# A change to a kernel

A Trainium2 kernel in raw Bass. Each change is traced through the code before it is run; then its result is given, and at the end why.

## The inputs

From the reference program:

~~~python
kernel_name = 'mk_conv_seq_d2_conv_nchw192_914bc8'
~~~

The reference program's inputs, by name, type and shape:

~~~text
x: float32 [8, 192, 64, 64]
L0_conv_ln_w: float32 [192]
L0_conv_ln_b: float32 [192]
L0_conv_in_proj_w: float32 [384, 192]
L0_conv_conv_w: float32 [192, 1, 3, 3]
L0_conv_conv_b: float32 [192]
L0_conv_x_proj_w: float32 [4, 20, 192]
L0_conv_dt_proj_w: float32 [4, 192, 12]
L0_conv_dt_proj_b: float32 [4, 192]
L0_conv_A_log: float32 [4, 192, 4]
L0_conv_Ds: float32 [4, 192]
L0_conv_out_norm_w: float32 [192]
L0_conv_out_norm_b: float32 [192]
L0_conv_out_proj_w: float32 [192, 192]
L1_conv_g_w: float32 [96, 192]
L1_conv_g_b: float32 [96]
L1_conv_theta_w: float32 [96, 192]
L1_conv_theta_b: float32 [96]
L1_conv_phi_w: float32 [96, 192]
L1_conv_phi_b: float32 [96]
L1_conv_W_w: float32 [192, 96]
L1_conv_W_b: float32 [192]
~~~

## The kernel

This version passes the check below. Parts that the changes do not touch are left out, as marked.

~~~python
from contextlib import ExitStack
import numpy as np
import concourse.bass as bass
from concourse import mybir
F32 = mybir.dt.float32
F32R = mybir.dt.float32r
ALU = mybir.AluOpType
ACT = mybir.ActivationFunctionType
AX = mybir.AxisListType
B, C, HH, WW = 8, 192, 64, 64
L = HH * WW
P = 128
R = C - P
NS, RANK, K = 4, 12, 4
O = 96
T = 512
NCH = L // T
RPC = T // WW
NX = RANK + 2 * NS
NT = NS + NS // 2
NP = NT // 2
LO = 32
ORDER = (0, 2, 1, 3)
EV = 2 * NCH
STORE = (3, 5, 7, 9, 11, 13, 14, 15)
ONE = NX + 2 * NS
PW = WW + 2
G = K * NCH
MT = L // P
MP = MT // 2
NU = 4 * NCH
ALOG_MAX = 85.0
V_LNW, V_LNB, V_CB, V_DS, V_ONW, V_ONB, V_WB = 0, 2, 4, 6, 14, 16, 18
V_A, V_TAP, V_TB, V_PB, NV = 20, 44, 62, 63, 64
def build(nc, nb, x, vec, w_in, w_x, w_dt, sel, fold, ident, w_out, w_att, gb, w_w, out):
    xr = x.rearrange("b c h w -> b c (h w)")
    outr = out.rearrange("b c h w -> b c (h w)")
    ctx = ExitStack()
    with ctx:
        def sb(name, shape, dt=F32, where=ctx):
            return where.enter_context(nc.sbuf_tensor(name, shape, dt))
        def sem(name):
            return ctx.enter_context(nc.semaphore(name))
        pad0 = sb("pad0", [P, PW * PW])
# ... lines 45 to 47 left out
            ycol = sb("ycol", [P, L], where=at_pad1)
        pad1 = sb("pad1", [P, PW * PW])
# ... lines 50 to 60 left out
        yn = sb("yn", [O, T], where=aty)
# ... lines 62 to 70 left out
        vecs = sb("vecs", [P, NV])
# ... lines 72 to 89 left out
        wa1 = sb("wa1", [P, 3 * O])
        ww = sb("ww", [O, C])
        padi = [pad0[:, :].rearrange("p (h w) -> p h w", w=PW), pad1[:, :].rearrange("p (h w) -> p h w", w=PW)]
        Y = [pad0, gate[:, 1]]
        def chunk(t, c, order, lo=0, hi=P):
            if order == 0:
                return t[lo:hi, bass.ds(c * T, T)].rearrange("p (a b) -> p a b", b=WW)
            return t[lo:hi, 0:L].rearrange("p (h w) -> p w h", w=WW)[:, bass.ds(c * RPC, RPC), :]
        def flat(ap):
            return ap.rearrange("p (a b) -> p a b", b=WW)
# ... lines 100 to 104 left out
        nb_ = sb("nb", [P, T], where=vx)
# ... lines 106 to 111 left out
        fa = sb("fa", [P, 2, T], where=vx)
# ... lines 113 to 118 left out
        na = sb("na", [P, T], where=lnx)
# ... lines 120 to 139 left out
        ps = ctx.enter_context(nc.psum_tensor("ps", [P, 8, T], F32))
        rden = nc.dram_tensor("rden", [T], F32, kind="Internal").ap()
        ct = nc.dram_tensor("ct", [4 * NS, L], F32, kind="Internal").ap()
        rows = [nc.dram_tensor(f"rows{i}", [NS, T], F32, kind="Internal").ap() for i in range(2)]
# ... lines 144 to 147 left out
        def barrier(eng, b, n):
            eng.sem_inc(mark, 1)
            eng.drain().then_inc(stage_done, 1)
            eng.wait_ge(stage_done, b * (5 * stages) + (5 * (n + 1) + 5))
            eng.sem_inc(mark, 1)
        S = {n: sem(n) for n in (
# ... lines 154 to 166 left out
        LOADS = [(vecs[:, :], vec), (foldw[:, R:P], fold), (eye[:, :], ident), (wo0[:, R:C], w_out[0:P, 0:P]), (wo0[:, 0:R], w_out[0:P, P:C]),
# ... lines 168 to 187 left out
        NL = 16 * len(LOADS)
        def run_chunks(eng, b, body):
            def place(at):
                if not 0 <= at < G:
                    return None
                k, n = ORDER[at // NCH], at % NCH
                return k, n if k < 2 else NCH - 1 - n
            for at in range(G):
                body(at, at % 2, b * G + at, place(at - 1), place(at), place(at + 1), place(at + 2))
        def run_project(eng, step, early=None):
            step(0, 0, "np")
            step(1, 1, "np")
            step(2, 0, "npc")
            with eng.Fori(0, (NCH - 4) // 2) as cc:
                for e in range(2):
                    step(cc * 2 + (3 + e), (3 + e) % 2, "npcu")
            step(NCH - 1, 1, "pcu")
            for n, which in ((0, "cu"), (1, "cu"), (2, "u")):
                if early:
                    early(n)
                step(NCH + n, n % 2, which)
        def run_mix(eng, step):
            step(-1, 1, "n")
            step(0, 0, "np")
            with eng.Fori(0, (NCH - 4) // 2) as cc:
                for e in range(2):
                    step(cc * 2 + (1 + e), (1 + e) % 2, "np")
            step(NCH - 3, 1, "np")
            step(NCH - 2, 0, "np")
            step(NCH - 1, 1, "p")
        def run_attend(eng, attend):
            attend(0, 0, False, True)
            with eng.Fori(0, (NCH - 2) // 2) as cc:
                for e in range(2):
                    attend(cc * 2 + (1 + e), (1 + e) % 2, True, True)
            attend(NCH - 1, 1, True, False)
        TOPS = [0] + [2] * 4 + [3] * 8 + [0] * 3
        FIRST_TOP = [sum(TOPS[:m]) for m in range(MP)]
        assert sum(TOPS) == NU
        LAG = 2
        DEN_AT, RB_AT, WY_AT, WR_AT = 5, 8, 10, 12
        @block.sync
        def _(sp):
# ... lines 231 to 235 left out
            def load(im, i, c, q):
                sp.wait_ge(S["x_free"], i + 1)
                sl = bass.ds(c * T, T)
                sp.dma_start(xa[:, q, :], xr[im, 0:P, sl]).then_inc(S[f"x_loaded{q}"], 16)
                sp.dma_start(xb[0:R, q, :], xr[im, P:C, sl]).then_inc(S[f"x_loaded{q}"], 16)
            for q in range(2):
                load(0, q, q, q)
            with sp.Fori(0, nb) as b:
                sp.wait_ge(S["out_stored"], b * (32 * NCH) + 32)
                sp.sem_inc(mark, 1)
                with sp.Fori(1, NCH // 2) as cc:
# ... lines 247 to 250 left out
                def body(at, par, g, before, now, nxt, after):
# ... lines 252 to 255 left out
                    else:
                        if at == EV:
                            sp.wait_ge(S["xs_ready"], b * NCH + NCH)
                        m = LO + 16 * (k // 2) + RANK
                        src = xsf[m:m + NS, bass.ds(c * T, T)]
                    sp.wait_ge(S["dbu_ready"], g * NP + 1)
                    sp.dma_start(rows[par], src).then_inc(S["rows_saved"], 16)
# ... lines 263 to 265 left out
                    for half in range(2):
                        part = rows[par].rearrange("(e w) t -> w e t", w=2)[half:half + 1].to_broadcast([R, 2, T])
                        sp.dma_start(bs[par][half * R:half * R + R, 2, :, :], part).then_inc(S[f"b_loaded{par}"], 16)
                    if at in STORE:
                        sp.wait_ge(S["xlo_ready"], b * EV + (at + 2))
# ... lines 271 to 276 left out
                            sp.wait_ge(S["c_stored1"], b * (32 * 7) + 32 * 7)
                        sp.wait_ge(S["cbc_ready"], g * NP + 1)
                        for m, row in ((0, RANK + NS), (2 * NS, R + RANK + NS)):
                            m += NS * (k // 2)
                            src = ct[m:m + NS, :].rearrange("r (h w) -> r h w", w=WW)[:, :, c * RPC:(c + 1) * RPC]
                            dst = xhl[par][row:row + NS, :].bitcast(F32).rearrange("p (h w) -> p h w", w=RPC)
                            sp.dma_start(dst, src).then_inc(S[f"c_loaded{par}"], 16)
                run_chunks(sp, b, body)
                barrier(sp, b, 0)
                with sp.Fori(0, NCH // 2) as cc:
                    for q in range(2):
                        load(b, (b * 2 + 1) * NCH + cc * 2 + q, cc * 2 + q, q)
                for q in range(2):
                    load((b + 1) % nb, (b * 2 + 2) * NCH + q, q, q)
                def store(c):
                    sp.wait_ge(S["fin_ready"], (b * NCH + c) * 2 + 4)
                    sl = bass.ds(c * T, T)
                    sp.dma_start(outr[b, 0:P, sl], fa[:, 0, :]).then_inc(S["out_stored"], 16)
                    sp.dma_start(outr[b, P:C, sl], fa[0:R, 1, :]).then_inc(S["out_stored"], 16)
                def attend(c, par, before, nxt):
                    i = b * NCH + c
                    d = b * (NCH - 1) + c
                    if before:
                        sp.wait_ge(S["yraw_ready"], i + 1)
                        sp.dma_start(dcol[:, :], yraw[O:O + 1, :].rearrange("o (p j) -> o p j", j=4)).then_inc(S["den_loaded"], 16)
                        sp.wait_ge(S["rden_ready"], i)
                        sp.dma_start(rden.rearrange("(p j) -> p j", j=4), rcol[:, :]).then_inc(S["den_saved"], 16)
                        sp.wait_ge(S["den_saved"], d * 16)
                        sp.dma_start(rdb[:, :], rden.unsqueeze(0).to_broadcast([O, T])).then_inc(S["rb_loaded"], 16)
                        store(c - 1)
                    if nxt:
                        sp.wait_ge(S["nmx_ready"], i + 2)
                        for t in range(4):
                            sp.dma_start(thc[1 - par][0][O:O + 1, t * P:(t + 1) * P].bitcast(F32), nmr[:, t:t + 1].bitcast(F32))\
                                .then_inc(S["shift_loaded"], 16)
                run_attend(sp, attend)
                store(NCH - 1)
            sp.wait_ge(S["out_stored"], nb * (32 * NCH) + 32)
            for q in range(2):
                sp.wait_ge(S[f"x_loaded{q}"], nb * (32 * NCH) + 32)
        @block.tensor
        def _(pe):
            mm = pe.matmul
            pe.wait_ge(s_load, NL)
            mm(ps[0:1, 0, 0:3 * P], vecs[:, V_LNB:V_LNB + 1], win0[:, :], start=True, stop=False)
            mm(ps[0:1, 0, 0:3 * P], vecs[0:R, V_LNB + 1:V_LNB + 2], win1[0:R, :], start=False, stop=True).then_inc(S["bias_row"], 1)
            barrier(pe, 0, -1)
            def mean_of(bank, a, r, s):
                mm(ps[:, bank, :], avg[:, :], a, start=True, stop=False)
                mm(ps[:, bank, :], avg[:, :], r, start=False, stop=True).then_inc(S[s], 1)
            def first_mean(q, im):
                pe.wait_ge(S[f"x_loaded{q}"], im * (32 * NCH) + 32)
                pe.wait_ge(S["xb_zero"], im + 1)
                mean_of(0, xa[:, q, :], xb[:, q, :], "mean_ready")
            def first_var(im):
                pe.wait_ge(S["sq_ready"], im * (4 * NCH) + 2)
                mean_of(1, sqa[:, :], sqb[:, :], "var_ready")
# ... lines 334 to 338 left out
            with pe.Fori(0, nb) as b:
                def two(bank, part):
                    w0 = slice(part * P, part * P + P)
                    mm(ps[:, bank, :], win0[:, w0], na[:, :], start=True, stop=False)
                    return mm(ps[:, bank, :], win1[:, w0], nb_[:, :], start=False, stop=True)
                def remainder(c):
                    if isinstance(c, int) and c == 0:
                        pe.wait_ge(S["tapw_ready"], b * 19 + 19)
                        pe.sem_inc(mark, 1)
                    pe.wait_ge(S["rem_free"], (b * NCH + c) + 1)
                    for j in range(6):
                        src = padi[1][:, bass.ds(c * RPC + j // 2, RPC), 2 * (j % 2):2 * (j % 2) + WW]
                        m = mm(flat(ps[:, 5, :]), tapw[:, j, :], src, start=(j == 0), stop=(j == 5))
                    m.then_inc(S["rem_ready"], 1)
# ... lines 353 to 373 left out
                def xdbl(k, c, e):
                    pe.wait_ge(S["xlo_ready"], e + 1)
                    w = slice((k // 2) * P, (k // 2) * P + P)
                    mm(ps[:, 0, :], wx0[:, w], u[:, 0, c * T:(c + 1) * T], start=True, stop=False)
                    mm(ps[:, 0, :], wx1[:, w], u[:, 1, c * T:(c + 1) * T], start=False, stop=True)\
                        .then_inc(S["xdbl_ready"], 1)
                def dtproj(k, c, at, g):
                    if at < EV:
                        pe.wait_ge(S["xd_ready"], b * EV + (at + 1))
                    elif at == EV:
                        pe.wait_ge(S["xs_ready"], b * NCH + NCH)
                    pe.wait_ge(S["dt_ready"], g + 1)
                    hi = P if at < EV else R
                    src = xd[:, :] if at < EV else xsf[0:R, c * T:(c + 1) * T]
                    for r in range(2):
                        m = mm(ps[:, 6 + r, :], wdt[0:hi, (2 * k + r) * P:(2 * k + r + 1) * P], src, start=True, stop=True)
                    m.then_inc(S["dtpre_ready"], 1)
                def spread(q, k, c, at, g):
                    pe.wait_ge(S["hc_ready"], g * NP + (q + 3))
                    if q == 0 and at < EV:
                        pe.wait_ge(S["xlo_ready"], b * EV + (at + 2))
                    if q == 0 and at >= EV:
                        pe.wait_ge(S[f"c_loaded{at % 2}"], b * (32 * NCH) + 32 * ((at - EV) // 2 + 1))
                    for e in range(2):
                        j = 2 * q + e
                        src = flat(xhl[at % 2][:, :]) if at < EV else xhl[at % 2][:, :].rearrange("p (h w) -> p w h", w=RPC)
                        m = mm(flat(ps[:, 4 + e, :]), selr[:, j * P:(j + 1) * P], src, start=True, stop=True)
                    m.then_inc(S["cbc_ready"], 1)
                def sum_first(k, c, g):
                    pe.wait_ge(S["y1_added"], g + 1)
                    pe.sem_inc(mark, 1)
                    y = chunk((u[:, 0] if k == 0 else pad0), c, k % 2)
                    mm(flat(ps[:, 1, :]), (skip0 if k == 0 else eye)[:, :], y, start=True, stop=False)
                    pe.wait_ge(S["hc_ready"], g * NP + 4)
                    for e in range(2):
                        m = mm(ps[:, 1, :], eye[:, :], hc[:, 0, e, :], start=False, stop=False)
                    m.then_inc(S["summed"], 1)
                def old_col(c, g):
                    pe.wait_ge(S["y1_added" if g is None else "y0_added"], b * G + (EV + 1) if g is None else g + 1)
                    mm(flat(ps[:, 1, :]), eye[:, :], chunk(pad0, c, 1), start=True, stop=False)
                def add_col(g):
                    pe.wait_ge(S["hc_ready"], g * NP + 4)
                    for e in range(2):
                        m = mm(ps[:, 1, :], eye[:, :], hc[:, 0, e, :], start=False, stop=False)
                    m.then_inc(S["summed"], 1)
                def old_rest_col(c, g):
                    pe.wait_ge(S["y1_added"], g + 1)
                    mm(ps[:, 0, :], eye1[R:P, :], ycol[R:P, c * T:(c + 1) * T], start=True, stop=False)
                def rest_col(k, g):
                    if k == 1:
                        pe.wait_ge(S["y1_added"], g + 1)
                    pe.wait_ge(S["hc_ready"], g * NP + 6)
                    for e in range(2):
                        m = mm(ps[:, 0, :], foldw[:, :], hc[:, 2, e, :], start=(k == 1 and e == 0), stop=(e == 1))
                    m.then_inc(S["summed"], 1)
                def sum_second(g):
                    pe.wait_ge(S["hc_ready"], g * NP + 5)
                    for e in range(2):
                        m = mm(ps[:, 1, :], eye[:, :], hc[:, 1, e, :], start=False, stop=(e == 1))
                    m.then_inc(S["summed"], 1)
                def sum_rest(k, c, g):
                    pe.wait_ge(S["y0_added"], g + 2)
                    y = chunk((u[:, 1] if k == 0 else gate[:, 1]), c, k % 2)
                    mm(flat(ps[:, 1, :]), (skip1 if k == 0 else eye1)[:, :], y, start=True, stop=False)
                    pe.wait_ge(S["hc_ready"], g * NP + 6)
                    for e in range(2):
                        m = mm(ps[:, 1, :], foldw[:, :], hc[:, 2, e, :], start=False, stop=(e == 1))
                    m.then_inc(S["summed"], 1)
# ... lines 442 to 472 left out
                def early(n):
                    if n == 0:
                        pe.wait_ge(S["u_ready"], b * NCH + 2)
                        pe.sem_inc(mark, 1)
                        xdbl(0, 0, b * EV)
                        dtproj(0, 0, 0, g_0)
                    elif n == 1:
                        pe.wait_ge(S["u_ready"], b * NCH + 3)
                        pe.sem_inc(mark, 1)
                        xdbl(0, 1, b * EV + 1)
                run_project(pe, step, early)
                dtproj(0, 1, 1, g_0 + 1)
                pe.wait_ge(S["gate_ready"], b * NCH + (NCH + 1))
                pe.wait_ge(S["rem_free"], b * NCH + (NCH + 1))
                pe.sem_inc(mark, 1)
                spread(0, 0, 0, 0, g_0)
                pe.wait_ge(S["u_ready"], b * NCH + (NCH + 1))
                run_chunks(pe, b, body)
                barrier(pe, b, 0)
                i_0 = b * NCH
                def theta_of(xa_, xb_):
                    mm(ps[0:O, 7, :], wa0[:, 0:O], xa_, start=True, stop=False)
                    mm(ps[0:O, 7, :], wa1[0:R, 0:O], xb_, start=False, stop=True).then_inc(S["theta_ready"], 1)
                def top(j, i, par, t, m, bank):
                    if j == 0:
                        pe.wait_ge(S["thh_ready"], i + 1)
                    pe.wait_ge(S["top_read"], i * NU + (j + 1))
                    mm(ps[:, bank, :], thc[par][0][0:O, t * P:(t + 1) * P], phh[0:O, bass.ds(m * T, T)],
                       start=True, stop=True).then_inc(S["top_ready"], 1)
                def early_top(c, t):
                    m = c - 1
                    if t == 0:
                        pe.wait_ge(S["phh_ready"], i_0 + c)
                        pe.wait_ge(S["thh_ready"], i_0 + 1)
                    pe.wait_ge(S["top_read"], i_0 * NU + m * 4 + (t + 1))
                    mm(ps[:, 6 + t % 2, :], thc[0][0][0:O, t * P:(t + 1) * P], phh[0:O, bass.ds(m * T, T)],
                       start=True, stop=True).then_inc(S["top_ready"], 1)
                def step(c, par, which):
                    i, j = b * NCH + c, b * NCH + (c + 1)
                    n = (b * 2 + 1) * NCH + (c + 1)
                    q = 1 - par
                    if "n" in which:
                        mm(ps[:, 0, :], avg[:, :], pad0[:, bass.ds((c + 1) * T, T)], start=True, stop=False)
                        pe.wait_ge(S["yt_ready"], j + 1)
                        if isinstance(c, int) and c < 0:
# ... lines 518 to 520 left out
                    if "p" in which:
                        pe.wait_ge(S["gated_ready"], i * 2 + 4)
                        for bank, lo, hi in ((2, R, C), (3, 0, P)):
                            mm(ps[:, bank, :], wo0[:, lo:hi], oa[:, :], start=True, stop=False)
                            m = mm(ps[:, bank, :], wo1[:, lo:hi], ob[:, :], start=False, stop=True)
                        m.then_inc(S["mixed"], 1)
                    if "n" in which:
                        pe.wait_ge(S["sq_ready"], n * 2 + 2)
                        mean_of(1, sqa[:, :], sqb[:, :], "var_ready")
                    early = "p" in which and not (isinstance(c, int) and c == 0)
                    if early:
                        early_top(c, 0)
                        early_top(c, 1)
                    if "p" in which:
                        pe.wait_ge(S["x1_ready"], i * 2 + 2)
                        pe.wait_ge(S["phl_ready"], i + 1)
                        mm(ps[:, 4, :], wa0[:, O:O + P], na[:, :], start=True, stop=False)
                        mm(ps[:, 4, :], wa1[:, O:O + P], nb_[:, :], start=False, stop=True)\
                            .then_inc(S["phi_ready"], 1)
                        if not early:
                            theta_of(na[:, :], nb_[0:R, :])
                        pe.wait_ge(S["gtl_ready"], i + 1)
                        for t in range(T // P):
                            dst = ps[:, 5, t * P:t * P + O]
                            mm(dst, na[:, t * P:(t + 1) * P], wa0[:, 2 * O:3 * O], start=True, stop=False)
                            m = mm(dst, nb_[:, t * P:(t + 1) * P], wa1[:, 2 * O:3 * O], start=False, stop=True)
                        m.then_inc(S["gt_ready"], 1)
                    if early:
                        early_top(c, 2)
                        early_top(c, 3)
                run_mix(pe, step)
                def theta(c, i, before):
                    if before:
                        pe.wait_ge(S["fin_ready"], i * 2 - 2)
                    theta_of(pad0[:, bass.ds(c * T, T)], pad1[0:R, bass.ds(c * T, T)])
                def shift(i):
                    pe.wait_ge(S["nmx_ready"], i + 1)
                    for t in range(4):
                        q = mm(ps[O:O + 1, 7, t * P:(t + 1) * P], nmx[:, t:t + 1], eye[:, :], start=True, stop=True)
                    q.then_inc(S["shift_ready"], 1)
                def scores(mp, c, i, par, first):
                    s = i * MP + mp
                    hi, lo = thc[par]
                    early = mp == 0 and first
                    if mp == 0 and not first:
                        pe.wait_ge(S["thl_ready"], i + 1)
                        pe.wait_ge(S["shift_loaded"], b * (64 * (NCH - 1)) + (c * 64 + 64))
                    pe.wait_ge(S["pf_ready"], s + 1)
                    if early:
                        for e in range(2):
                            mm(ps[:, e, :], phh[:, e * P:(e + 1) * P], lo[:, :], start=True, stop=False)
                        shift(i)
                        pe.wait_ge(S["thc_ready"], b + 1)
                    for e in range(2):
                        m = 2 * mp + e
                        dst = ps[:, 2 * (mp % 2) + e, :]
                        kk = phh[:, m * P:(m + 1) * P]
                        mm(dst, kk, hi[:, :], start=not early, stop=False)
                        q = mm(dst, phl[:, m * P:(m + 1) * P], hi[:, :], start=False, stop=early)
                        if not early:
                            q = mm(dst, kk, lo[:, :], start=False, stop=True)
                    q.then_inc(S["st_ready"], 1)
                def weigh(mp, i):
                    s = i * MP + mp
                    pe.wait_ge(S["pl_ready"], s + 3)
                    if mp == 0:
                        pe.wait_ge(S["yraw_ready"], i + 1)
                    for e in range(2):
                        m = 2 * mp + e
                        dst = ps[0:O + 1, 4, :]
                        mm(dst, gth[:, m, :], ph[:, mp % 2, e, :], start=(m == 0), stop=False)
                        mm(dst, gtl[:, m, :], ph[:, mp % 2, e, :], start=False, stop=False)
                        q = mm(dst, gth[:, m, :], pl[:, mp % 2, e, :], start=False, stop=(m == MT - 1))
                    q.then_inc(S["pv_ready"], 1)
                def turn_den(i):
                    pe.wait_ge(S["yraw_ready"], i + 2)
                    for t in range(4):
                        q = mm(ps[:, 7, t:t + 1], yraw[O:O + 1, t * P:(t + 1) * P], eye[O:O + 1, O:O + 1],
                               start=True, stop=True)
                    q.then_inc(S["den_ready"], 1)
                def spread_den(i):
                    pe.wait_ge(S["rden_ready"], i + 1)
                    for t in range(4):
                        q = mm(ps[0:O, 7, t * P:(t + 1) * P], rbt[:, t, :], eye[:, :], start=True, stop=True)
                    q.then_inc(S["rb_ready"], 1)
                def output(i, part, bank=7):
                    if part == 0:
                        pe.wait_ge(S["yn_ready"], i + 2)
                    elif bank == 7:
                        pe.wait_ge(S["fin_ready"], i * 2 + 3)
                    lo, hi = ((0, P), (P, C))[part]
                    mm(ps[0:hi - lo, bank, :], ww[:, lo:hi], yn[:, :], start=True, stop=True).then_inc(S["wy_ready"], 1)
                i_0 = b * NCH
                def attend(c, par, before, nxt):
                    i = i_0 + c
                    for mp in range(MP):
                        scores(mp, c, i, par, not before)
                        if mp == 0 and nxt:
                            theta(c + 1, i + 1, before)
                        blocks = range(FIRST_TOP[mp], FIRST_TOP[mp] + TOPS[mp]) if nxt else ()
                        for j in blocks[:2]:
                            top(j, i + 1, 1 - par, j // (NU // 4), j % (NU // 4), 5 + j % 2)
                        if mp >= LAG:
                            weigh(mp - LAG, i)
                        elif before:
                            weigh(mp - LAG + MP, i - 1)
                        for j in blocks[2:]:
                            top(j, i + 1, 1 - par, j // (NU // 4), j % (NU // 4), 5 + j % 2)
                        if before:
                            if mp == WY_AT:
                                if nxt:
                                    pe.wait_ge(S["thf_ready"], i + 2)
                                output(i - 1, 0)
                            if mp == WR_AT:
                                output(i - 1, 1)
# ... lines 636 to 653 left out
        def _(act):
            A = act.activation
# ... lines 656 to 663 left out
            def squares(n):
                act.wait_ge(S["dev_ready"], n * 2 + 2)
                A(sqa[:, :], da[:, :], ACT.Square).then_inc(S["sq_ready"], 1)
                A(sqb[0:R, :], db[:, :], ACT.Square).then_inc(S["sq_ready"], 1)
            def deviation(n):
                act.wait_ge(S["var_ready"], n + 1)
                A(lnv[:, :], ps[:, 1, :], ACT.Ln, bias=eps[:, :]).then_inc(S["rstd_ready"], 1)
                act.wait_ge(S["rstd_ready"], n * 2 + 1)
                A(rstd[:, :], lnv[:, :], ACT.Exp, scale=-0.5).then_inc(S["rstd_ready"], 1)
            squares(0)
            deviation(0)
            with act.Fori(0, nb) as b:
                def sigmoid(dst, src, name, at):
                    A(dst, src, ACT.Exp, scale=-1.0).then_inc(S[name], 1)
                    act.wait_ge(S[name], at + 1)
                    A(dst, dst, ACT.Ln, bias=1.0).then_inc(S[name], 1)
                    act.wait_ge(S[name], at + 2)
                    A(dst, dst, ACT.Exp, scale=-1.0).then_inc(S[name], 1)
                def step(c, par, which):
# ... lines 683 to 702 left out
                    if "p" in which:
# ... lines 704 to 710 left out
                        A(u[:, 0, bass.ds(c * T, T)], ps[:, 2, :], ACT.Identity, bias=vecs[:, V_CB:V_CB + 1],
                          scale=vecs[:, V_TAP + 4:V_TAP + 5]).then_inc(S["tap_ready"], 1)
                def copy_xd(at, g):
                    act.wait_ge(S["xdbl_ready"], b * EV + (at + 1))
                    act.wait_ge(S["dtpre_ready"], g + 1)
                    act.wait_ge(S["rows_saved"], g * 16 + 16)
                    A(xd[0:NX, :], ps[0:NX, 0, :], ACT.Copy).then_inc(S["xd_ready"], 1)
                def store_xs(c):
                    A(chunk(xsf, c, 1, 0, R), flat(ps[0:R, 0, :]), ACT.Identity, bias=eye[0:R, ONE:ONE + 1]).then_inc(S["xs_ready"], 1)
                def copy_high(at, g):
                    act.wait_ge(S["cbc_ready"], g * NP + 1)
                    if at - 2 in STORE:
                        act.wait_ge(S["c_stored1"], b * (32 * 7) + 32 * (STORE.index(at - 2) + 1))
                    A(xhl[at % 2][:, :], ps[:, 0, :], ACT.Copy).then_inc(S["xhi_ready"], 1)
                def soft_abs(g):
                    act.wait_ge(S["dtpre_ready"], g + 2)
                    A(za[:, :, :], ps[:, 6:8, :], ACT.Abs).then_inc(S["soft_ready"], 1)
                def soft_relu(g):
                    A(ze[:, :, :], ps[:, 6:8, :], ACT.Relu).then_inc(S["soft_ready"], 1)
                def soft_exp(g):
                    act.wait_ge(S["soft_ready"], g * 5 + 1)
                    A(za[:, :, :], za[:, :, :], ACT.Exp, scale=-1.0).then_inc(S["soft_ready"], 1)
                def soft_one(g):
                    act.wait_ge(S["soft_ready"], g * 5 + 3)
                    A(ps[:, 6:8, :], za[:, :, :], ACT.Identity, bias=1.0).then_inc(S["soft_ready"], 1)
                def soft_log(par, g):
                    act.wait_ge(S["du_ready"], g * 2)
                    A(dt[par][:, :, :], za[:, :, :], ACT.Ln, bias=1.0).then_inc(S["soft_ready"], 1)
                def decay(k, q, e, s, par, g):
                    if q == 0 and e == 0:
                        act.wait_ge(S["dt_ready"], g + 2)
                    j = 2 * q + e
                    act.wait_ge(S["scan_link"], s * 2 + (e + 5))
                    A(ps[:, 2 + e, :], dt[par][:, 0 if j < NS else 1, :], ACT.Exp,
                      scale=negA[:, k * NT + j:k * NT + j + 1]).then_inc(S["dA_ready"], 1)
                def add_y0(k, c, g):
                    act.wait_ge(S["summed"], g * NP + 5)
                    A(chunk(pad0, c, k % 2), flat(ps[:, 1, :]), ACT.Copy).then_inc(S["y0_added"], 1)
                def add_y1(k, c, g):
                    act.wait_ge(S["summed"], g * NP + 6)
                    if k % 2:
                        A(ycol[R:P, c * T:(c + 1) * T], ps[R:P, 0, :], ACT.Copy).then_inc(S["y1_added"], 1)
                    else:
                        A(chunk(gate[:, 1], c, 0, R, P), flat(ps[R:P, 1, :]), ACT.Copy).then_inc(S["y1_added"], 1)
                def body(at, par, g, before, now, nxt, after):
                    s = g * NP
# ... lines 757 to 809 left out
                add_y0(K - 1, 0, g_0 + G - 1)
                add_y1(K - 1, 0, g_0 + G - 1)
                barrier(act, b, 0)
                def split_theta(i, par):
                    act.wait_ge(S["theta_ready"], i + 1)
                    A(thf[:, :], ps[0:O, 7, :], ACT.Identity, bias=vecs[0:O, V_TB:V_TB + 1])\
                        .then_inc(S["thf_ready"], 1)
                    act.wait_ge(S["thf_ready"], i + 1)
                    A(thc[par][0][0:O, :], thf[:, :], ACT.Copy).then_inc(S["thh_ready"], 1)
                def step(c, par, which):
                    i, j = b * NCH + c, b * NCH + (c + 1)
                    n = (b * 2 + 1) * NCH + (c + 1)
                    if "n" in which:
                        squares(n)
                        deviation(n)
                    if "p" in which:
                        act.wait_ge(S["x1_ready"], i * 2 + 2)
                        A(pad0[:, bass.ds(c * T, T)], na[:, :], ACT.Copy)
                        A(pad1[0:R, bass.ds(c * T, T)], nb_[0:R, :], ACT.Copy)
                        act.wait_ge(S["phi_ready"], i + 1)
                        A(phf[:, :], ps[0:O, 4, :], ACT.Identity, bias=vecs[0:O, V_PB:V_PB + 1])\
                            .then_inc(S["phf_ready"], 1)
                        act.wait_ge(S["phf_ready"], i + 1)
                        A(phh[0:O, bass.ds(c * T, T)], phf[:, :], ACT.Copy).then_inc(S["phh_ready"], 1)
                        act.wait_ge(S["gt_ready"], i + 1)
                        A(gth[:, bass.ds(c * 4, 4), 0:O], ps[:, 5, :].rearrange("p (t n) -> p t n", n=P)[:, :, 0:O],
                          ACT.Copy).then_inc(S["gth_ready"], 1)
                        act.wait_ge(S["phl_ready"], i + 2)
                        if isinstance(c, int) and c == 0:
                            split_theta(i, 0)
                run_mix(act, step)
                def take_shift(i, par):
                    act.wait_ge(S["thl_ready"], i + 1)
                    act.wait_ge(S["shift_ready"], b + 1)
                    A(thc[par][0][O:O + 1, :], ps[O:O + 1, 7, :], ACT.Copy).then_inc(S["thc_ready"], 1)
                def read_sum(i):
                    act.wait_ge(S["pv_ready"], i * MP + (MP + 2))
                    act.wait_ge(S["yn_ready"], i + 1)
                    A(yraw[:, :], ps[0:O + 1, 4, :], ACT.Copy).then_inc(S["yraw_ready"], 1)
                i_0 = b * NCH
                def attend(c, par, before, nxt):
                    i = i_0 + c
                    for mp in range(MP):
                        s = i * MP + mp
                        if mp == LAG and before:
                            read_sum(i - 1)
                        act.wait_ge(S["st_ready"], s + 1)
                        act.wait_ge(S["pl_ready"], s + 1)
                        A(pf[:, mp % 2, :, :], ps[:, 2 * (mp % 2):2 * (mp % 2) + 2, :], ACT.Exp)\
                            .then_inc(S["pf_ready"], 1)
                        if mp == 0 and nxt:
                            split_theta(i + 1, 1 - par)
                        act.wait_ge(S["pf_ready"], s + 3)
                        act.wait_ge(S["pv_ready"], s + 1)
                        A(ph[:, mp % 2, :, :], pf[:, mp % 2, :, :], ACT.Copy).then_inc(S["ph_ready"], 1)
                act.wait_ge(S["thc_set"], b * 2 + 2)
                take_shift(i_0, 0)
# ... lines 867 to 871 left out
        def _(pool):
            for t in (win1[:, :], wo1[:, :], wa1[:, :], wx0[:, :], wx1[:, :], wdt[:, :], foldw[:, :], skip1[:, :], eye1[:, :], selr[:, :].bitcast(F32), gate[:, 0, 0:NT * P]):
                pool.memset(t, 0.0).then_inc(S["pads_set"], 1)
            pool.wait_ge(s_load, NL)
# ... lines 876 to 879 left out
            def zero_rows(n, one, tiles):
                for t in tiles:
                    pool.memset(t, 0.0).then_inc(S["rows_zero"], 1)
                pool.wait_ge(S["rows_zero"], n)
                pool.sem_inc(mark, 1)
                pool.memset(nb_[R:R + 1, :], 1.0).then_inc(S["row_one"], 1)
                pool.wait_ge(S["row_one"], one)
                pool.sem_inc(mark, 1)
            zero_rows(2, 1, (sqb[R:P, :], nb_[R:P, :]))
            with pool.Fori(0, nb) as b:
# ... lines 890 to 899 left out
                pool.wait_ge(S["tapw_ready"], b * 19 + 19)
                pool.wait_ge(S["fin_ready"], b * (2 * NCH) + 2)
                pool.sem_inc(mark, 1)
                for r, t in enumerate(padi):
# ... lines 904 to 906 left out
                def residue(par, g):
                    pool.wait_ge(S["soft_ready"], g * 5 + 5)
                    pool.tensor_tensor(dt[par][:, :, :], dt[par][:, :, :], ze[:, :, :], ALU.add).then_inc(S["sp_ready"], 1)
                def times_u(k, c, par, g):
                    pool.wait_ge(S["dt_ready"], g + 2)
                    pool.wait_ge(S["dbu_ready"], g * NP + 4)
                    for r in range(2):
                        m = pool.tensor_tensor(flat(du[:, r, :]), flat(dt[par][:, r, :]), chunk(u[:, r], c, k % 2), ALU.mult)
                        m.then_inc(S["du_ready"], 1)
                    pool.wait_ge(S["du_ready"], g * 2 + 4)
                def drive(q, s, par, g):
                    if q == 0:
                        pool.wait_ge(S[f"b_loaded{par}"], (g - par) * 24 + 48)
                    pool.wait_ge(S["scan_link"], s * 2 + 2)
                    r = 0 if 2 * q < NS else 1
                    pool.tensor_tensor(dbu[:, q, :, :], bs[par][:, q, :, :],
                                       du[:, r:r + 1, :].to_broadcast([P, 2, T]), ALU.mult).then_inc(S["dbu_ready"], 1)
                def body(at, par, g, before, now, nxt, after):
                    if nxt:
                        times_u(*nxt, 1 - par, g + 1)
                        for q in range(NP):
                            if q == NP - 1 and after:
                                residue(par, g + 2)
                            drive(q, (g + 1) * NP + q, 1 - par, g + 1)
# ... lines 931 to 945 left out
                def set_row(n, t, v):
                    pool.memset(t.bitcast(F32), v).then_inc(S["att_set"], 1)
                    pool.wait_ge(S["att_set"], b * 4 + (n + 1))
                    pool.sem_inc(mark, 1)
# ... lines 950 to 958 left out
        def _(dve):
            TT, TS, STT = dve.tensor_tensor, dve.tensor_scalar, dve.scalar_tensor_tensor
            dve.wait_ge(s_load, NL)
            TS(negA[:, :], vecs[:, V_A:V_A + K * NT], ALOG_MAX, None, ALU.min).then_inc(S["consts_set"], 1)
            for r in range(2):
                dve.tensor_reduce(dsum[:, r:r + 1], vecs[:, V_DS + 4 * r:V_DS + 4 * r + 4], AX.X, ALU.add)\
# ... lines 965 to 981 left out
            def link(ins, name, n):
                ins.then_inc(S[name], 1)
                dve.wait_ge(S[name], n)
            def deviate(n, srca, srcb):
                dve.wait_ge(S["mean_ready"], n + 1)
                TT(da[:, :], srca, ps[:, 0, :], ALU.subtract).then_inc(S["dev_ready"], 1)
                TT(db[:, :], srcb, ps[0:R, 0, :], ALU.subtract).then_inc(S["dev_ready"], 1)
            def first_deviate(im):
                dve.wait_ge(S["norm_ready"], im * (2 * NCH) + 2)
                deviate(im * (2 * NCH), xa[:, 0, :], xb[0:R, 0, :])
                dve.wait_ge(S["dev_ready"], im * (4 * NCH) + 2)
                dve.sem_inc(S["x_free"], 1)
            def first_norm(im):
                dve.wait_ge(S["rstd_ready"], im * (4 * NCH) + 2)
                TT(na[:, :], da[:, :], rstd[:, :], ALU.mult).then_inc(S["norm_ready"], 1)
                TT(nb_[0:R, :], db[:, :], rstd[0:R, :], ALU.mult).then_inc(S["norm_ready"], 1)
            first_deviate(0)
            first_norm(0)
            with dve.Fori(0, nb) as b:
                def convolve(c):
                    w = b * NCH + c
                    acc = chunk(u[:, 0], c, 0)
                    for n in range(8):
                        t = n if n < 4 else n + 1
                        dy, dx = t // 3, t % 3
                        src = padi[0][:, bass.ds(c * RPC + dy, RPC), dx:dx + WW]
                        if n > 0:
                            dve.wait_ge(S["conv_link"], w * 7 + n)
                        STT(acc, src, vecs[:, V_TAP + t:V_TAP + t + 1], acc, ALU.mult, ALU.add)\
                            .then_inc(S["conv_link" if n < 7 else "conv_ready"], 1)
                def step(c, par, which):
# ... lines 1013 to 1027 left out
                    if "n" in which:
                        dve.wait_ge(S["rstd_ready"], n * 2 + 2)
                        if "p" in which:
                            dve.wait_ge(S["xc_ready"], j)
                        TT(na[:, :], da[:, :], rstd[:, :], ALU.mult).then_inc(S["norm_ready"], 1)
                        TT(nb_[0:R, :], db[:, :], rstd[0:R, :], ALU.mult).then_inc(S["norm_ready"], 1)
                    if "p" in which:
                        dve.wait_ge(S["zs_ready"], i * 3 + 3)
# ... lines 1036 to 1038 left out
                    if "u" in which:
                        w = b * NCH + (c - 3)
                        dve.wait_ge(S["cs_ready"], w * 3 + 3)
                        sl = bass.ds((c - 3) * T, T)
                        TT(u[:, :, sl], u[:, :, sl], cs[:, :, :], ALU.mult).then_inc(S["u_ready"], 1)
                dve.memset(xd[:, :], 1.0).then_inc(S["zero_h"], 1)
                dve.wait_ge(S["zero_h"], b * (K + 1) + 1)
                dve.sem_inc(S["scan_set"], 1)
                def low_half(at):
                    dve.wait_ge(S["xhi_ready"], b * EV + (at + 1))
                    TT(xhl[at % 2][R:P, :], ps[R:P, 0, :], xhl[at % 2][R:P, :].bitcast(F32), ALU.subtract).then_inc(S["xlo_ready"], 1)
                def residue(g):
                    dve.wait_ge(S["soft_ready"], g * 5 + 4)
                    STT(ps[:, 6:8, :], ps[:, 6:8, :], -1.0, za[:, :, :], ALU.add, ALU.subtract).then_inc(S["res_ready"], 1)
                def softplus(par, g):
                    dve.wait_ge(S["res_ready"], g + 1)
                    dve.wait_ge(S["sp_ready"], g + 1)
                    STT(dt[par][:, :, :], ps[:, 6:8, :], -1.0, dt[par][:, :, :], ALU.mult, ALU.add).then_inc(S["dt_ready"], 1)
                def scans(k, q, s):
                    step = -1 if k >= 2 else 1
                    end = T - 1 if step == 1 else 0
                    dve.wait_ge(S["dbu_ready"], s + 5)
                    for e in range(2):
                        j = 2 * q + e
                        dve.wait_ge(S["dA_ready"], s * 2 + (e + 1))
                        dve.tensor_tensor_scan(h[:, j, ::step], ps[:, 2 + e, ::step], dbu[:, q, e, ::step],
                                               h[:, j, end:end + 1], ALU.mult, ALU.add)\
                            .then_inc(S["scan_link"], 1)
                def times_c(q, s):
                    dve.wait_ge(S["scan_link"], s * 2 + 8)
                    dve.wait_ge(S["cbc_ready"], s + 5)
                    dve.wait_ge(S["summed"], s + 1)
                    TT(hc[:, q, :, :], h[:, 2 * q:2 * q + 2, :], ps[:, 4:6, :], ALU.mult).then_inc(S["hc_ready"], 1)
# ... lines 1072 to 1092 left out
                def early(n):
                    if n == 1:
                        low_half(0)
                    elif n == 2:
                        residue(g_0)
                        softplus(0, g_0)
                        low_half(1)
# ... lines 1100 to 1110 left out
                def add_rem(c, q):
                    TT(flat(yt[0:R, q, :]), flat(gate[R:P, 1, bass.ds(c * T, T)]), chunk(ycol, c, 1, R, P), ALU.add)\
                        .then_inc(S["yt_ready"], 1)
                def low_theta(i, par):
                    dve.wait_ge(S["thh_ready"], i + 1)
                    TT(thc[par][1][0:O, :], thf[:, :], thc[par][0][0:O, :].bitcast(F32), ALU.subtract)\
                        .then_inc(S["thl_ready"], 1)
                def early_top(m, t, col, bank):
                    dve.wait_ge(S["top_ready"], i_0 * NU + m * 4 + (t + 1))
                    dve.tensor_reduce(mx[:, t, col:col + 1], ps[:, bank, :], AX.X, ALU.max).then_inc(S["top_read"], 1)
                def step(c, par, which):
                    i, j = b * NCH + c, b * NCH + (c + 1)
# ... lines 1123 to 1128 left out
                    if "p" in which:
                        dve.wait_ge(S["mixed"], i + 1)
                        dve.wait_ge(S[f"x_loaded{par}"], (b * 2 + 1) * (16 * NCH) + (c - par) * 16 + 32)
                        dve.wait_ge(S["gtl_ready"], i + 1)
                        TT(na[:, :], ps[:, 2, :], xa[:, par, :], ALU.add).then_inc(S["x1_ready"], 1)
                        TT(nb_[0:R, :], ps[0:R, 3, :], xb[0:R, par, :], ALU.add).then_inc(S["x1_ready"], 1)
                        dve.wait_ge(S["x1_ready"], i * 2 + 2)
                        dve.sem_inc(S["x_free"], 1)
# ... lines 1137 to 1140 left out
                    if "n" in which:
                        dve.wait_ge(S["rstd_ready"], n * 2 + 2)
                        at = j * 2
                        STT(da[:, :], da[:, :], vecs[:, V_ONW:V_ONW + 1], rstd[:, :], ALU.mult, ALU.mult).then_inc(S["mix_link"], 1)
                        STT(db[:, :], db[:, :], vecs[0:R, V_ONW + 1:V_ONW + 2], rstd[0:R, :], ALU.mult, ALU.mult)\
                            .then_inc(S["mix_link"], 1)
# ... lines 1147 to 1175 left out
                def top(j, i):
                    dve.wait_ge(S["top_ready"], i * NU + (j + 1))
                    t, m = j // (NU // 4), j % (NU // 4)
                    dve.tensor_reduce(mx[:, t, m:m + 1], ps[:, 5 + j % 2, :], AX.X, ALU.max)\
                        .then_inc(S["top_read"], 1)
                def negate(i, c, first=False):
                    dve.wait_ge(S["top_read"], i * NU + NU + 2)
                    if first:
                        dve.wait_ge(S["mx_link"], i + NCH)
                        dve.tensor_reduce(nmx[:, :], mx[:, :, 0:4], AX.X, ALU.max, negate=True)\
                            .then_inc(S["nmx_ready"], 1)
                    else:
                        dve.wait_ge(S["shift_loaded"], b * (64 * (NCH - 1)) + c * 64)
                        dve.tensor_reduce(nmr[:, :], mx[:, :, :], AX.X, ALU.max, negate=True)\
                            .then_inc(S["nmx_ready"], 1)
                def low_exp(mp, s):
                    dve.wait_ge(S["ph_ready"], s + 1)
                    TT(pl[:, mp % 2, :, :], pf[:, mp % 2, :, :], ph[:, mp % 2, :, :].bitcast(F32), ALU.subtract)\
                        .then_inc(S["pl_ready"], 1)
                def invert(c):
                    dve.wait_ge(S["den_loaded"], b * (16 * (NCH - 1)) + (c * 16 + 16))
                    dve.reciprocal(rcol[:, :], dcol[:, :]).then_inc(S["rden_ready"], 1)
                def divide(c):
                    dve.wait_ge(S["rb_loaded"], b * (16 * (NCH - 1)) + (c * 16 + 16))
                    TT(yn[:, :], yraw[0:O, :], rdb[:, :], ALU.mult).then_inc(S["yn_ready"], 1)
                def invert_last(i):
                    dve.wait_ge(S["den_ready"], b + 1)
                    dve.reciprocal(rcol[:, :], ps[:, 7, 0:4]).then_inc(S["inv_link"], 1)
                    dve.wait_ge(S["inv_link"], b + 1)
                    for t in range(4):
                        m = TS(rbt[:, t, :], avg[:, 0:O], 0.0, rcol[:, t:t + 1], ALU.mult, ALU.add)
                    m.then_inc(S["rden_ready"], 1)
                def divide_last(i):
                    dve.wait_ge(S["rb_ready"], b + 1)
                    TT(yn[:, :], yraw[0:O, :], ps[0:O, 7, :], ALU.mult).then_inc(S["yn_ready"], 1)
                def finish(c, i, part, bank=7):
                    dve.wait_ge(S["wy_ready"], i * 2 + (part + 1))
                    if part == 0:
                        dve.wait_ge(S["out_stored"], i * 32 + 32)
                    hi = (P, R)[part]
                    STT(fa[0:hi, part, :], ps[0:hi, bank, :], vecs[0:hi, V_WB + part:V_WB + part + 1],
                        (pad0, pad1)[part][0:hi, bass.ds(c * T, T)], ALU.add, ALU.add).then_inc(S["fin_ready"], 1)
                i_0 = b * NCH
                def attend(c, par, before, nxt):
                    i = i_0 + c
                    for mp in range(MP):
                        if mp == 1 and nxt:
                            low_theta(i + 1, 1 - par)
                        if nxt:
                            for j in range(FIRST_TOP[mp], FIRST_TOP[mp] + TOPS[mp]):
                                top(j, i + 1)
                            if mp > 0 and FIRST_TOP[mp] == NU and FIRST_TOP[mp - 1] < NU:
                                negate(i + 1, c + 1)
                        low_exp(mp, i * MP + mp)
                        if before:
                            if mp == DEN_AT:
                                invert(c - 1)
                            if mp == RB_AT:
                                divide(c - 1)
                            if mp == WY_AT:
                                finish(c - 1, i - 1, 0)
                            if mp == WR_AT:
                                finish(c - 1, i - 1, 1)
# ... lines 1239 to 1249 left out
def kernel(x, L0_conv_ln_w, L0_conv_ln_b, L0_conv_in_proj_w, L0_conv_conv_w, L0_conv_conv_b, L0_conv_x_proj_w,
# ... lines 1251 to 1256 left out
    def put(col, v, twice=False):
        v = f(v)
        vec[:, col] = v[:P]
        vec[:, col + 1] = rem2(v)
# ... lines 1261 to 1263 left out
    ds, al, cw = f(L0_conv_Ds), f(L0_conv_A_log), f(L0_conv_conv_w).reshape(C, 9)
# ... lines 1265 to 1299 left out
    aps = [nc.dram_tensor(n, a.shape, F32, kind="ExternalInput").ap() for n, a in arrays.items()]
    res = nc.dram_tensor("out", [_nb, C, HH, WW], F32, kind="ExternalOutput").ap()
# ... lines 1302 to 1306 left out
~~~

## The check

Each version is built for the chip and then run in the instruction-level simulator with its race detector on. The run must end, and the outputs must be finite and agree with the reference within bounds. A version can fail by a data race, a semaphore race, a deadlock, NaN or inf, wrong values, a read of memory that it has not written, or a refusal by the build. The simulator fills memory that was never written with NaN and refuses most reads of bytes that still belong to an earlier tile.

## Change 1, to the kernel above

~~~diff
--- before.py
+++ after.py
@@ -292,7 +292,7 @@
                     sp.wait_ge(S["fin_ready"], (b * NCH + c) * 2 + 4)
                     sl = bass.ds(c * T, T)
                     sp.dma_start(outr[b, 0:P, sl], fa[:, 0, :]).then_inc(S["out_stored"], 16)
-                    sp.dma_start(outr[b, P:C, sl], fa[0:R, 1, :]).then_inc(S["out_stored"], 16)
+                    sp.dma_start(outr[b, P:C, sl], fa[R:P, 1, :]).then_inc(S["out_stored"], 16)
                 def attend(c, par, before, nxt):
                     i = b * NCH + c
                     d = b * (NCH - 1) + c
@@ -492,7 +492,7 @@
                 i_0 = b * NCH
                 def theta_of(xa_, xb_):
                     mm(ps[0:O, 7, :], wa0[:, 0:O], xa_, start=True, stop=False)
-                    mm(ps[0:O, 7, :], wa1[0:R, 0:O], xb_, start=False, stop=True).then_inc(S["theta_ready"], 1)
+                    mm(ps[0:O, 7, :], wa1[:, 0:O], xb_, start=False, stop=True).then_inc(S["theta_ready"], 1)
                 def top(j, i, par, t, m, bank):
                     if j == 0:
                         pe.wait_ge(S["thh_ready"], i + 1)
@@ -538,7 +538,7 @@
                         mm(ps[:, 4, :], wa1[:, O:O + P], nb_[:, :], start=False, stop=True)\
                             .then_inc(S["phi_ready"], 1)
                         if not early:
-                            theta_of(na[:, :], nb_[0:R, :])
+                            theta_of(na[:, :], nb_[:, :])
                         pe.wait_ge(S["gtl_ready"], i + 1)
                         for t in range(T // P):
                             dst = ps[:, 5, t * P:t * P + O]
@@ -552,7 +552,7 @@
                 def theta(c, i, before):
                     if before:
                         pe.wait_ge(S["fin_ready"], i * 2 - 2)
-                    theta_of(pad0[:, bass.ds(c * T, T)], pad1[0:R, bass.ds(c * T, T)])
+                    theta_of(pad0[:, bass.ds(c * T, T)], pad1[:, bass.ds(c * T, T)])
                 def shift(i):
                     pe.wait_ge(S["nmx_ready"], i + 1)
                     for t in range(4):
@@ -608,8 +608,8 @@
                         pe.wait_ge(S["yn_ready"], i + 2)
                     elif bank == 7:
                         pe.wait_ge(S["fin_ready"], i * 2 + 3)
-                    lo, hi = ((0, P), (P, C))[part]
-                    mm(ps[0:hi - lo, bank, :], ww[:, lo:hi], yn[:, :], start=True, stop=True).then_inc(S["wy_ready"], 1)
+                    lo = (0, R)[part]
+                    mm(ps[:, bank, :], ww[:, lo:lo + P], yn[:, :], start=True, stop=True).then_inc(S["wy_ready"], 1)
                 i_0 = b * NCH
                 def attend(c, par, before, nxt):
                     i = i_0 + c
@@ -1212,8 +1212,8 @@
                     dve.wait_ge(S["wy_ready"], i * 2 + (part + 1))
                     if part == 0:
                         dve.wait_ge(S["out_stored"], i * 32 + 32)
-                    hi = (P, R)[part]
-                    STT(fa[0:hi, part, :], ps[0:hi, bank, :], vecs[0:hi, V_WB + part:V_WB + part + 1],
+                    hi, lo = (P, R)[part], (0, R)[part]
+                    STT(fa[lo:P, part, :], ps[lo:P, bank, :], vecs[lo:P, V_WB + part:V_WB + part + 1],
                         (pad0, pad1)[part][0:hi, bass.ds(c * T, T)], ALU.add, ALU.add).then_inc(S["fin_ready"], 1)
                 i_0 = b * NCH
                 def attend(c, par, before, nxt):
~~~

### Trace

1. The hunks, in order.
 - `store`: the second DMA reads `fa[R:P, 1, :]` instead of `fa[0:R, 1, :]`, shape [64, 512].
 - `theta_of`: the second matmul takes `wa1[:, 0:O]`, so its contraction grows from 64 to 128 rows; output stays `ps[0:96, 7, :]`.
 - Mix caller: `nb_[:, :]` replaces `nb_[0:R, :]`.
 - Attention caller: `pad1[:, ...]` replaces `pad1[0:R, ...]`.
 - `output`: for part 1 the weights become `ww[:, 64:192]` and the output `ps[:, bank, :]`; part 0 keeps `ww[:, 0:128]`.
 - `finish`: for part 1, output, PSUM input and pointer scalar start at partition 64; the residual stays `pad1[0:64, ...]`.
 No wait, increment or allocation changes.

2. Store. `outr[b, P:C, sl]` has 192 - 128 = 64 rows, and `fa[R:P, 1, :]` has 128 - 64 = 64 rows of 512. `fa` is [128, 2, 512], so the access is in bounds. Does the writer fill those rows? `fa[lo:P, part, :]` with part = 1 gives `fa[64:128, 1, :]`, so yes. The wait `fin_ready >= (b*NCH + c)*2 + 4` assumes an initial offset of 2: for c = 0 it is met after both finishes. The count of STT instructions per chunk is still two. This closes.

3. Output shapes. Part 0: lo = 0, columns 0:128 of `ww`, which is [96, 192]. Part 1: lo = 64, columns 64:192, 128 columns. Partition p of the result holds output channel 64 + p, so channels 128..191 sit on partitions 64..127. Partitions 0..63 repeat channels 64..127 and `finish` part 1 does not read them. N = 512 fp32 is one bank of 2 KiB. The contraction is over 96 rows of both `ww` and `yn`. Values are right.

4. Does the wider PSUM write collide? Part 0 already wrote all 128 partitions of bank 7. Part 1 waits on `fin_ready >= i*2 + 3`, which with offset 2 means that part 0's finish has read the bank. At `mp == WR_AT` = 12, theta for the next chunk was issued at mp = 0, and `output` part 0 waited on `thf_ready >= i + 2`. `start=True` sets a fresh group. The printed callers in the loop use bank 7; the final calls that may pass another bank are left out, so the last chunk's banks cannot be checked here.

5. Theta in the mix, chunk 0. `na` and `nb_` are the operands. What is in `nb_[64:128]`? `zero_rows`, given `nb_[R:P, :]`, clears it and sets `nb_[64] = 1.0`; its printed call stands before the image loop. The neighbouring phi matmul already contracts `nb_[:, :]` under the same waits. `wa1` was cleared by the pool memset, and row 64 would matter only in columns 0:96. A bias on row 64 would be expected in columns 2*O:3*O for `gb`, since theta and phi take V_TB and V_PB in their activations. The load itself is left out. On what is printed the added terms are products with zero.

6. Theta in attention. For c + 1 = 1 the source is `pad1[:, 512:1024]`, for 4 it is 2048:2560, for 7 it is 3584:4096; `pad1` has 66*66 = 4356 columns, so it is in bounds. Who writes rows 64:128? The mix writes only `A(pad1[0:R, bass.ds(c * T, T)], nb_[0:R, :], ACT.Copy)`. Rows 64:128 were last written by `A(ycol[R:P, c * T:(c + 1) * T], ps[R:P, 0, :], ACT.Copy)` in the scan stage. `ycol` is entered in `at_pad1` before `pad1` is allocated, so the two appear to share bytes.

7. Follow that further. Numerically the bytes are finite and the weights zero, so theta would not change. In ordering, `ycol` writes precede `barrier(act, b, 0)`, and PE passes the same stage before attention. The DVE `add_rem` only reads `ycol`, so there is no conflict with the PE read. But no printed line rewrites `pad1[R:P]` under the name `pad1` after `ycol`. The check refuses a read of bytes that still belong to another tile, so this is a real suspect. The exact allocation lines are left out, so the finding is possible rather than certain.

8. Finish, part 1. The values give hi = 64, lo = 64:
 - output `fa[64:128, 1, :]`, SBUF;
 - in0 `ps[64:128, 7, :]`, PSUM, start 64;
 - pointer scalar `vecs[64:128, 19:20]`, SBUF, start 64;
 - in1 `pad1[0:64, ...]`, SBUF, start 0.
 All are on 64 partitions, and all but the pointer scalar are by 512. Does the bias exist there? `put` fills `vec[:, col + 1] = rem2(v)` over 128 rows; the body of `rem2` is left out, but the name suggests the remainder twice.

9. Is the operand placement legal? There is at most one PSUM tensor input, which is fine. The two SBUF inputs are the pointer scalar at 64 and `pad1` at 0. In its VectorE page the Trainium skill states that the compiler back end compares start partitions of the SBUF inputs of `scalar_tensor_tensor`, with the pointer scalar included, and refuses the instruction with NCC_IBIR297 when they differ. The exemption it names concerns a pointer scalar in PSUM; `vecs` is an `sb(...)` tensor, so it does not apply. 64 is not 0, so the instruction breaks the rule.

10. Did the old line keep it? `vecs[0:64]` and `pad1[0:64]` both started at 0. Other printed instructions keep it too: `add_rem` reads `gate[R:P, ...]` and `ycol` rows R:P, both at 64, and only its output starts at 0. `low_half` reads PSUM and SBUF both at 64. The mix STT uses `db`, `vecs[0:R]` and `rstd[0:R]`, all at 0. Part 0 of `finish` has lo = 0 throughout. So part 1 of `finish` is the one printed place where two SBUF inputs of a vector instruction start apart.

11. Could it be only a hold? By the same page, differing quadrants of a pointer scalar and an input hold the next instruction, and this instruction is not one with two SBUF tensor inputs. On the silicon it would therefore run; the refusal comes from the build rule.

12. Ranking. The operand rule in `finish` is met at build time and depends on no schedule. The `pad1[R:P]` read would come later, in simulation, and rests partly on unprinted allocation. Data order, semaphore counts, PSUM bounds and arithmetic otherwise hold. The expected outcome is a refusal by the build over the STT whose scalar starts at partition 64 and whose residual starts at partition 0. The remaining doubt is whether the check applies that comparison.

Verdict before the run: the build refuses it (chance of passing: 25 in 100).

### Result

The version read memory that it had not written, or went out of bounds.

~~~text
RuntimeError: Attempt to read data for sbuf tensor pad1 (id: 9) accessed memory that's potentially conflicting with
  - ycol (line 41, 
~~~

## Trying a fix

Steps 6 and 7 found it: the refused `pad1` read (id 9) is attention theta's `pad1[:, ...]`, whose rows 64:128 hold `ycol`; line 41 is `ycol`'s, the rest is cut. Theta needs 64 rows there. Step 9's operand clash in `finish` is mended too.

~~~diff
--- before.py
+++ after.py
@@ -491,7 +491,7 @@
                 barrier(pe, b, 0)
                 i_0 = b * NCH
-                def theta_of(xa_, xb_):
+                def theta_of(xa_, xb_, hi=P):
                     mm(ps[0:O, 7, :], wa0[:, 0:O], xa_, start=True, stop=False)
-                    mm(ps[0:O, 7, :], wa1[:, 0:O], xb_, start=False, stop=True).then_inc(S["theta_ready"], 1)
+                    mm(ps[0:O, 7, :], wa1[0:hi, 0:O], xb_, start=False, stop=True).then_inc(S["theta_ready"], 1)
                 def top(j, i, par, t, m, bank):
                     if j == 0:
@@ -553,5 +553,5 @@
                     if before:
                         pe.wait_ge(S["fin_ready"], i * 2 - 2)
-                    theta_of(pad0[:, bass.ds(c * T, T)], pad1[:, bass.ds(c * T, T)])
+                    theta_of(pad0[:, bass.ds(c * T, T)], pad1[0:R, bass.ds(c * T, T)], R)
                 def shift(i):
                     pe.wait_ge(S["nmx_ready"], i + 1)
@@ -1214,5 +1214,5 @@
                         dve.wait_ge(S["out_stored"], i * 32 + 32)
                     hi, lo = (P, R)[part], (0, R)[part]
-                    STT(fa[lo:P, part, :], ps[lo:P, bank, :], vecs[lo:P, V_WB + part:V_WB + part + 1],
+                    STT(fa[lo:P, part, :], ps[lo:P, bank, :], vecs[0:hi, V_WB + part:V_WB + part + 1],
                         (pad0, pad1)[part][0:hi, bass.ds(c * T, T)], ALU.add, ALU.add).then_inc(S["fin_ready"], 1)
                 i_0 = b * NCH
~~~

Attention theta again reads only the 64 rows that the mix writes under `pad1`, while the mix keeps its full contraction over `nb_`. In `finish` both SBUF inputs now start at partition 0 and the bias comes from the rows used originally. No count or allocation changes. The doubt left is a later fault in the wider part 1 output, in the last chunk's unprinted banks, or in the PSUM input starting at 64; passing is likely. Chance of passing: 82 in 100.

The patched version passed the check.

The run confirms that narrowing attention theta to rows 0:64 cures the refused read, without added order. It gives up the wider contraction in attention; the mix keeps it over `nb_[:, :]`. The scalar's move in `finish` was not tested alone and answers no refusal that a run showed, so the pass does not prove it needed. The patched version was not run on a chip. Line 41 in the message is the `return` of `sb`, through which every SBUF tensor printed here is allocated, so it is the name and not the line that picks out `ycol`.

## Why change 1 failed

The rule comes from the check: most reads under one name are refused where the bytes still belong to another tensor's data, and for this matmul operand that holds whatever weights multiply them. The kernel's limit `pad1[0:R, ...]` had kept theta to rows that the mix rewrites. On a chip the extra rows would likely meet zero weights and leave theta unchanged (not run; the loads of `wa1` are left out), so only the checker is known to object.

The trace in hindsight. Step 7 found the cause, but step 12 ranked it second because it "rests partly on unprinted allocation". Three printed facts made it near certain unless an earlier refusal came: `ycol = sb("ycol", [P, L], where=at_pad1)` stands in an inner block that ends just before `pad1 = sb("pad1", [P, PW * PW])`, the last printed write of those rows is to `ycol`, and the check refuses such reads.

Step 12 made the `finish` placement of step 9 the first failure, assuming that this check's build applies NCC_IBIR297. The failing version reached the simulator with that placement, so the check's build did not refuse it. The patched version starts both SBUF inputs at partition 0, which keeps the rule of step 9.

To carry over. When a read, such as a matmul's operand, is widened over more rows of a tensor that shares bytes with another, find the name under which each added row was last written, even where the matching weights are zero.
